# A change to a kernel

A Trainium2 kernel in raw Bass. Each change is traced through the code before it is run; then its result is given, and at the end why.

## The inputs

From the reference program:

~~~python
kernel_name = 'mk_conv_preact_d2_conv_nchw256_r2_c597e8'
~~~

The reference program's inputs, by name, type and shape:

~~~text
x: float32 [4, 128, 112, 112]
L0_conv_ln_gamma: float32 [128]
L0_conv_ln_beta: float32 [128]
L0_conv_w_qkv: float32 [384, 128]
L0_conv_b_qkv: float32 [384]
L0_conv_w_out: float32 [128, 128]
L0_conv_b_out: float32 [128]
L1_conv_Wqkv: float32 [128, 384]
L1_conv_bqkv: float32 [384]
L1_conv_dw_w: float32 [128, 1, 3, 3]
L1_conv_dw_b: float32 [128]
L1_conv_Wproj: float32 [128, 128]
L1_conv_bproj: float32 [128]
L1_conv_bn1_g: float32 [128]
L1_conv_bn1_b: float32 [128]
L1_conv_bn1_m: float32 [128]
L1_conv_bn1_v: float32 [128]
L1_conv_alpha1: float32 [1]
L1_conv_Wfc1: float32 [128, 1024]
L1_conv_bfc1: float32 [1024]
L1_conv_Wfc2: float32 [1024, 128]
L1_conv_bfc2: float32 [128]
L1_conv_bn2_g: float32 [128]
L1_conv_bn2_b: float32 [128]
L1_conv_bn2_m: float32 [128]
L1_conv_bn2_v: float32 [128]
L1_conv_alpha2: float32 [1]
~~~

## The kernel

This version passes the check below. Parts that the changes do not touch are left out, as marked.

~~~python
from contextlib import ExitStack
import numpy as np
import concourse.bass as bass
from concourse import mybir
F32 = mybir.dt.float32
BF16 = mybir.dt.bfloat16
ALU = mybir.AluOpType
ACT = mybir.ActivationFunctionType
AX = mybir.AxisListType
P = 128
NIMG, C, H, W = 4, 128, 112, 112
HW = H * W
WIN, NH, HD = 8, 8, 16
STRIP_ROWS = WIN
STRIPS = H // STRIP_ROWS
STRIP = STRIP_ROWS * W
GROUP_PAIRS = (4, 3)
GROUP_FIRST = (0, 4)
GROUPS = 2 * STRIPS
QUADS = 4
VCOLS = 2 * (HD + 1)
BLOCK_ROWS = 4
BLOCK = BLOCK_ROWS * W
BLOCKS = H // BLOCK_ROWS
CM = 1024
NF = CM // P
QW = W + 2
KV_TILES = STRIP // P
KV_CHUNKS = ((0, 2), (2, 2), (4, 2), (6, 1))
# ... lines 30 to 47 stand in the diff
        cm = sb("cm", [P, len(CMATS), P])
        w1 = sb("w1", [P, CM])
        w2 = sb("w2", [P, NF, P])
# ... lines 51 to 57 stand in the diff
        mv = sb("mv", [P, 2])
        gmv = sb("gmv", [P, 2])
        gdev = sb("gdev", [P, 2])
# ... lines 61 to 67 stand in the diff
        def wmat(name):
            return wm[:, WMATS.index(name), :]
        def cmat(name):
            return cm[:, CMATS.index(name), :]
        PAR = ["bq_s", "bk_lo", "bk_hi", "s1", "B1", "cb", "s2", "B2", "r1", "r2"]
        def par_(name):
            k = PAR.index(name)
            return par[:, k:k + 1]
        stack_b = ExitStack()
        xg = sb("xg", [P, 2, 512], F32, stack_b)
        lnst = sb("lnst", [P, 2, 4, 6], F32, stack_b)
        lnmv = sb("lnmv", [P, 2, 4, 2], F32, stack_b)
        lnve = sb("lnve", [P, 2, 4], F32, stack_b)
# ... lines 81 to 92 stand in the diff
        ob = sb("ob", [P, 2, 512], F32, stack_b)
        stack_b.close()
# ... lines 95 to 98 left out
        krel = sb("krel", [P, 2, 2, P], F32, stack_c)
        tb = sb("tb", [P, BLOCK], F32, stack_c)
# ... lines 101 to 106 stand in the diff
        bank = [ctx.enter_context(nc.psum_tensor(f"bank{n}", [P, 512], F32)) for n in range(8)]
        consts_loaded = sem("consts_loaded")
        x_loaded = sem("x_loaded")
        ones_set = sem("ones_set")
        waits_passed = sem("waits_passed")
        consts_cast = sem("consts_cast")
# ... lines 113 to 130 left out
        lnrs_ready = sem("lnrs_ready")
        xc_ready = sem("xc_ready")
        xnt_mm = sem("xnt_mm")
        xn_ready = sem("xn_ready")
        q_mm = sem("q_mm")
        q_ready = sem("q_ready")
        k_mm = sem("k_mm")
        k_ready = sem("k_ready")
        v_mm = sem("v_mm")
        v_ready = sem("v_ready")
        qk16_ready = sem("qk16_ready")
        smax_mm = sem("smax_mm")
        max_ready = sem("max_ready")
        mt_mm = sem("mt_mm")
        mt_ready = sem("mt_ready")
        st_mm = sem("st_mm")
        prob_ready = sem("prob_ready")
        pv_mm = sem("pv_mm")
        rden_ready = sem("rden_ready")
        oh_ready = sem("oh_ready")
        ot_mm = sem("ot_mm")
        ot_ready = sem("ot_ready")
        out_mm = sem("out_mm")
        ob_ready = sem("ob_ready")
        x1_ready = sem("x1_ready")
# ... lines 156 to 158 left out
        lq_ready = sem("lq_ready")
# ... lines 160 to 177 left out
        NCONST = 8
        def windows(s, gg):
            w0, n = 2 * GROUP_FIRST[gg], 2 * GROUP_PAIRS[gg]
            a = ximg[:, bass.ds(s * STRIP, STRIP)]
            return a.rearrange("p (r w c) -> p w r c", r=WIN, w=W // WIN)[:, w0:w0 + n]
# ... lines 183 to 200 stand in the diff
                    step(i * BLOCKS + s * 2 + bb, s, s * 2 + bb, bb,
                         isinstance(s, int) and s == STRIPS - 1 and bb == 1)
            strip(0)
            with eng.Fori(1, STRIPS - 1) as s:
                strip(s)
            strip(STRIPS - 1)
        def hold(eng):
            eng.sem_inc(waits_passed, 1)
        block = ctx.enter_context(nc.Block())
# ... lines 210 to 217 stand in the diff
            def store(i, b, bb, B):
                sp.wait_ge(y_ready, B + 1)
                sp.dma_start(out_d[bass.ds(i, 1), :, bass.ds(b * BLOCK, BLOCK)].rearrange("a p n -> p (a n)"),
                             yb[:, bb, :]).then_inc(y_stored[bb], 16)
            with sp.Fori(0, NIMG - 1) as i:
                def strip(s, last):
                    for bb in range(2):
                        store(i, s * 2 + bb, bb, i * BLOCKS + s * 2 + bb)
                    if last:
                        for bb in range(2):
                            sp.wait_ge(y_stored[bb], (i + 1) * (16 * STRIPS))
                    sp.dma_start(ximg[:, bass.ds(s * STRIP, STRIP)],
                                 x_d[bass.ds(i + 1, 1), :, bass.ds(s * STRIP, STRIP)]
                                 .rearrange("a p n -> p (a n)")).then_inc(x_loaded, 16)
                with sp.Fori(0, STRIPS - 1) as s:
                    strip(s, False)
                strip(STRIPS - 1, True)
            with sp.Fori(0, STRIPS) as s:
                for bb in range(2):
                    store(NIMG - 1, s * 2 + bb, bb, (NIMG - 1) * BLOCKS + s * 2 + bb)
            for bb in range(2):
                sp.wait_ge(y_stored[bb], 16 * NIMG * STRIPS)
        @block.gpsimd
        def _(pool):
            g = nc.gpsimd
# ... lines 243 to 249 stand in the diff
            def gn_coef(n):
                pool.wait_ge(gvar_ready, n + 1)
                hold(pool)
                g.tensor_tensor(gcoef[:, 0:1], gdev[:, 1:2], neghalf[:, 0:1], ALU.pow).then_inc(grs_ready, 1)
                pool.wait_ge(grs_ready, n + 1)
                hold(pool)
                g.tensor_scalar(gcoef[:, 1:2], gmv[:, 0:1], -1.0, gcoef[:, 0:1], ALU.mult, ALU.mult)\
                    .then_inc(gcoef_ready, 1)
            def ln_rstd(G, gg):
                n = GROUP_PAIRS[gg]
                pool.wait_ge(lnmv_ready, G + 1)
                hold(pool)
                g.tensor_scalar_add(lnve[:, gg, 0:n], lnmv[:, gg, 0:n, 1], LN_EPS).then_inc(lnve_ready, 1)
# ... lines 263 to 295 stand in the diff
                g.memset(qv[:, 0:1, :], 0.0)
                g.memset(qv[:, H + 1:H + 2, :], 0.0)
# ... lines 298 to 301 left out
        def _(act):
            a = nc.scalar
            act.wait_ge(par_ready, 1)
            def xn_evac(G, gg):
                n = P * GROUP_PAIRS[gg]
                act.wait_ge(xnt_mm, G + 1)
                a.activation(xn[:, gg, 0:n], bank[5][:, 0:n], ACT.Identity, bias=v("beta"),
                             scale=v("gamma")).then_inc(xn_ready, 1)
# ... lines 310 to 354 stand in the diff
                group_loop(act, i, step, prologue, epilogue)
                act.wait_ge(pad_ready, i + 1)
                def krel_evac(K, cc, n):
                    act.wait_ge(kv_ready, K + 1)
                    a.activation(krel[:, cc % 2, 0:n, :], kv[:, cc % 2, 0:n, 0, :], ACT.Relu)\
                        .then_inc(krel_ready, 1)
                def strip_c(s, first):
                    for bb in range(2):
                        B = i * BLOCKS + s * 2 + bb
                        act.wait_ge(lq_mm, B + 1)
# ... lines 365 to 371 stand in the diff
                            act.wait_ge(ctx_mm, K - 1)
                        krel_evac(K, cc, n)
                strip_c(0, True)
                with act.Fori(1, STRIPS) as s:
                    strip_c(s, False)
                act.wait_ge(mtap_mm, i + 1)
                for t in range(3):
                    m = a.activation(mtap[:, 3 * t:3 * t + 3, :],
                                     bank[t][:, 0:3 * P].rearrange("p (t o) -> p t o", o=P), ACT.Copy)
                m.then_inc(mtap_ready, 1)
                def step_d(B, s, b, bb, last):
                    for j in range(NF):
                        act.wait_ge(h_mm, B * NF + j + 1)
                        a.activation(hb[:, j, :], bank[j % 4][:, 0:BLOCK], ACT.Gelu,
                                     bias=fc1b[:, j:j + 1]).then_inc(h_ready, 1)
                block_loop(act, i, step_d)
# ... lines 388 to 396 stand in the diff
            d.tensor_tensor(par_("bk_lo"), v("bk"), v("mask_lo"), ALU.mult)
# ... lines 398 to 404 stand in the diff
                    d.memset(vx[64 * s:64 * s + 64, b, :, :, c:c + 1], 1.0)
            dve.wait_ge(par_chain, 2)
            d.tensor_tensor(par_("r1"), par_("r1"), v("g1"), ALU.mult)
            d.tensor_tensor(par_("r2"), par_("r2"), v("g2"), ALU.mult).then_inc(par_chain, 1)
            dve.wait_ge(par_chain, 3)
            d.tensor_tensor(par_("B1"), v("m1"), par_("r1"), ALU.mult)
            d.tensor_tensor(par_("B2"), v("m2"), par_("r2"), ALU.mult)
            d.tensor_tensor(par_("s1"), par_("r1"), v("a1"), ALU.add)
            d.tensor_tensor(par_("s2"), par_("r2"), v("a2"), ALU.add).then_inc(par_chain, 1)
            dve.wait_ge(par_chain, 4)
            d.tensor_tensor(par_("B1"), v("b1"), par_("B1"), ALU.subtract)
            d.tensor_tensor(par_("B2"), v("b2"), par_("B2"), ALU.subtract)
            dve.wait_ge(cb_mm, 1)
            d.tensor_tensor(par_("cb"), bank[7][:, 0:1], v("bproj"), ALU.add).then_inc(par_ready, 1)
            dve.wait_ge(par_ready, 1)
            def group_norm(n):
                dve.wait_ge(gst_ready, n + 1)
                hold(dve)
# ... lines 423 to 428 left out
                d.tensor_tensor(gdev[:, 0:1], gdev[:, 0:1], gdev[:, 0:1], ALU.mult).then_inc(gdev_ready, 1)
                dve.wait_ge(gvar_mm, n + 1)
                d.scalar_tensor_tensor(gdev[:, 1:2], bank[7][:, 2:3], GN_EPS, gmv[:, 1:2], ALU.add,
                                       ALU.add).then_inc(gvar_ready, 1)
            def gn_apply(G, s, gg):
                d.tensor_scalar(by_window(xg[:, gg, :], gg), windows(s, gg), gcoef[:, 0:1],
                                gcoef[:, 1:2], ALU.mult, ALU.add).then_inc(xg_ready, 1)
            def ln_stats(G, gg):
# ... lines 437 to 443 stand in the diff
                for t in range(n):
                    m = d.bn_aggr(lnmv[:, gg, t, :], lnst[:, gg, t, :])
                m.then_inc(lnmv_ready, 1)
            def ln_norm(G, gg):
# ... lines 448 to 503 stand in the diff
                for h in range(2):
# ... lines 505 to 527 stand in the diff
                hold(dve)
                with dve.Fori(0, GROUPS) as h:
                    d.bn_stats(gstats[:, bass.ds(h, 1), :].rearrange("p a c -> p (a c)"),
# ... lines 531 to 534 left out
                hold(dve)
                group_loop(dve, i, step, prologue, epilogue)
                group_norm(i * 2 + 1)
                dve.wait_ge(gcoef_ready, i * 2 + 2)
                hold(dve)
                def norm_strip(s, sp):
                    d.tensor_scalar(tst[:, sp, :], ximg[:, bass.ds(s * STRIP, STRIP)], gcoef[:, 0:1],
                                    gcoef[:, 1:2], ALU.mult, ALU.add).then_inc(tst_ready, 1)
                def strip_c(s, first):
                    for cc, (_, n) in enumerate(KV_CHUNKS):
                        K = (i * STRIPS + s) * len(KV_CHUNKS) + cc
                        dve.wait_ge(kv_mm, K + 1)
                        if not (first and cc < 2):
                            dve.wait_ge(ctx_mm, K - 1)
                        src = bank[2 + cc % 2][:, 0:2 * P * n].rearrange("p (t c) -> p t c", c=2 * P)
                        bias = cm[:, CMATS.index("bias_lk"):CMATS.index("bias_lk") + 2, :]\
                            .rearrange("p (a b) c -> p a (b c)", a=1).to_broadcast([P, n, 2 * P])
                        d.tensor_tensor(kv[:, cc % 2, 0:n].rearrange("p t b c -> p t (b c)"), src, bias,
                                        ALU.add).then_inc(kv_ready, 1)
# ... lines 554 to 565 left out
                dve.wait_ge(ctx_mm, (i + 1) * (STRIPS * len(KV_CHUNKS)))
                d.tensor_tensor(ctxt[:], bank[6][:, 0:P], cmat("cmask"), ALU.mult).then_inc(ctxt_ready, 1)
                def mix(B, b, bb):
                    d.tensor_scalar(tb[:], ximg[:, bass.ds(b * BLOCK, BLOCK)], gcoef[:, 0:1],
                                    gcoef[:, 1:2], ALU.mult, ALU.add).then_inc(tb_ready, 1)
                    dve.wait_ge(tb_ready, B + 1)
                    dve.wait_ge(conv_mm, B + 1)
                    d.scalar_tensor_tensor(zb[:], bank[4 + bb][:, 0:BLOCK], par_("cb"), tb[:], ALU.add,
                                           ALU.add).then_inc(zb_ready, 1)
                    dve.wait_ge(zb_ready, B + 1)
                    d.tensor_scalar(t1[:, bb, :], zb[:], par_("s1"), par_("B1"), ALU.mult, ALU.add)\
                        .then_inc(t1_ready, 1)
                def step_d(B, s, b, bb, last):
                    if not last:
                        mix(B + 1, b + 1, 1 - bb)
                    dve.wait_ge(ff_mm, B + 1)
                    d.scalar_tensor_tensor(z2[:], bank[6 + bb][:, 0:BLOCK], v("bfc2"), t1[:, bb, :],
                                           ALU.add, ALU.add).then_inc(z2_ready, 1)
                    dve.wait_ge(z2_ready, B + 1)
                    d.tensor_scalar(z3[:], z2[:], par_("s2"), par_("B2"), ALU.mult, ALU.add)\
                        .then_inc(t2_ready, 1)
                    if not (isinstance(b, int) and b < 2):
                        dve.wait_ge(y_stored[bb], (i * STRIPS + s) * 16)
                    dve.wait_ge(t2_ready, B + 1)
                    d.tensor_tensor(yb[:, bb, :], z3[:], ximg[:, bass.ds(b * BLOCK, BLOCK)],
                                    ALU.add).then_inc(y_ready, 1)
                mix(i * BLOCKS, 0, 0)
                block_loop(dve, i, step_d)
        @block.tensor
# ... lines 595 to 601 stand in the diff
                pe.wait_ge(gmv_ready, n + 1)
                mm(bank[7][:, 0:2], cmat("gmat"), mv[:], start=True, stop=True).then_inc(gmean_mm, 1)
                pe.wait_ge(gdev_ready, n + 1)
                mm(bank[7][:, 2:3], cmat("gmat"), gdev[:, 0:1], start=True, stop=True).then_inc(gvar_mm, 1)
# ... lines 606 to 714 stand in the diff
                group_loop(pe, i, step, prologue, epilogue)
                group_norm(i * 2 + 1)
                pe.wait_ge(ob_ready, (i + 1) * GROUPS)
                def lq(s, sp, bb):
                    B = i * BLOCKS + s * 2 + bb
                    mm(bank[4 + bb][:, 0:BLOCK], wmat("lwq"), tst[:, sp, bb * BLOCK:(bb + 1) * BLOCK],
                       start=True, stop=True).then_inc(lq_mm, 1)
                def lkv(sp, cc):
                    t0, n = KV_CHUNKS[cc]
                    for t in range(n):
                        m = mm(bank[2 + cc % 2][:, 2 * P * t:2 * P * t + 2 * P],
                               tst[:, sp, P * (t0 + t):P * (t0 + t) + P],
# ... lines 727 to 729 left out
                def context(K, cc, first=False, last=False):
# ... lines 731 to 736 left out
                def strip_c(s, sp, first):
                    K0 = (i * STRIPS + s) * len(KV_CHUNKS)
                    pe.wait_ge(tst_ready, i * STRIPS + s + 1)
                    for bb in range(2):
                        if not first:
                            pe.wait_ge(lq_ready, i * BLOCKS + s * 2 + bb - 1)
# ... lines 743 to 764 left out
                pe.wait_ge(lq_ready, (i + 1) * BLOCKS)
                pe.wait_ge(mtap_ready, i + 1)
                def conv(B, b, bb):
                    for t, (dy, dx) in enumerate(TAPS):
                        src = qimg[:, bass.ds(b * (BLOCK_ROWS * QW) + dy * QW, BLOCK_ROWS * QW)]\
# ... lines 770 to 772 left out
                def fc1(B, bb, j):
                    pe.wait_ge(h_ready, B * NF + j - 3) if j >= 4 else None
                    mm(bank[j % 4][:, 0:BLOCK], w1[:, P * j:P * j + P], t1[:, bb, :], start=True,
                       stop=True).then_inc(h_mm, 1)
                def fc2(B, bb, j):
                    pe.wait_ge(h_ready, B * NF + j + 1)
                    m = mm(bank[6 + bb][:, 0:BLOCK], w2[:, j, :], hb[:, j, :], start=(j == 0),
# ... lines 780 to 783 left out
                def step_d(B, s, b, bb, last):
# ... lines 785 to 789 left out
                    if not last:
                        conv(B + 1, b + 1, 1 - bb)
                    for j in range(NF - LAG, NF):
# ... lines 793 to 799 stand in the diff
    grp = np.arange(P) // (C // 32)
# ... lines 801 to 810 stand in the diff
    import concourse.bacc as _bacc
    from concourse.bass_utils import run_bass_kernel_spmd as _run
    a = {k: np.asarray(t) for k, t in inputs.items()}
    eye, gmat, cmask, sel, mask_lo, mask_hi = _constants()
    o = _HEAD_ORDER
    wqkv, bqkv = a["L0_conv_w_qkv"], a["L0_conv_b_qkv"]
    lw, lb = a["L1_conv_Wqkv"], a["L1_conv_bqkv"]
    col = {
        "gamma": a["L0_conv_ln_gamma"], "beta": a["L0_conv_ln_beta"], "bq": bqkv[0:C][o],
        "bk": bqkv[C:2 * C][o], "bout": a["L0_conv_b_out"], "dwb": a["L1_conv_dw_b"],
        "bproj": a["L1_conv_bproj"], "g1": a["L1_conv_bn1_g"], "b1": a["L1_conv_bn1_b"],
        "m1": a["L1_conv_bn1_m"], "v1": a["L1_conv_bn1_v"], "a1": np.broadcast_to(a["L1_conv_alpha1"], (C,)),
# ... lines 823 to 838 stand in the diff
        "x_in": a["x"].reshape(NIMG, C, HW),
        "vec_in": vec,
        "fc1b_in": a["L1_conv_bfc1"].reshape(NF, P).T,
        "dw_in": a["L1_conv_dw_w"].reshape(C, 9),
        "wm_in": np.stack([wmats[n] for n in WMATS], axis=1),
# ... lines 844 to 849 stand in the diff
    args = [nc.dram_tensor(k, t.shape, mybir.dt.from_np(t.dtype), kind="ExternalInput").ap()
            for k, t in arrays.items()]
    args.append(nc.dram_tensor("y_out", (NIMG, C, HW), F32, kind="ExternalOutput").ap())
    build(nc, *args)
    r = _run(nc, [arrays], core_ids=[0])
    return r.results[0]["y_out"].reshape(NIMG, C, H, W)
~~~

## The check

Each version is built for the chip and then run in the instruction-level simulator with its race detector on. The run must end, and the outputs must be finite and agree with the reference within bounds. A version can fail by a data race, a semaphore race, a deadlock, NaN or inf, wrong values, a read of memory that it has not written, or a refusal by the build. The simulator fills memory that was never written with NaN and refuses most reads of bytes that still belong to an earlier tile.

## Change 1, to the kernel above

~~~diff
--- before.py
+++ after.py
@@ -30,18 +30,18 @@
 TAPS = [(dy, dx) for dy in range(3) for dx in range(3)]
 GN_EPS, LN_EPS, BN_EPS = 1e-5, 1e-5, 1e-5
 VEC = ["gamma", "beta", "bq", "bk", "bout", "dwb", "bproj", "g1", "b1", "m1", "v1", "a1", "bfc2",
-       "g2", "b2", "m2", "v2", "a2", "mask_lo", "mask_hi"]
+       "g2", "b2", "m2", "v2", "a2", "mask_lo", "mask_hi", "bv", "blq"]
 NVEC = len(VEC)
 WMATS = ["wq", "wk", "wv", "wout", "lwq", "lwk", "lwv", "wproj"]
-CMATS = ["ident", "gmat", "cmask", "sel", "bias_v", "bias_lk", "bias_lv"]
-def build(nc, x_d, vec_d, fc1b_d, dw_d, wm_d, cm_d, w1_d, w2_d, out_d):
+CMATS = ["ident", "gmat", "cmask", "bias_lk", "bias_lv"]
+def build(nc, x_d, vec_d, fc1b_d, dw_d, wm_d, cm_d, w1_d, w2_d, sel_d, out_d):
     with ExitStack() as ctx:
         def sb(name, shape, dt=F32, stack=ctx):
             return stack.enter_context(nc.sbuf_tensor(name, shape, dt))
         def sem(name):
             return ctx.enter_context(nc.semaphore(name))
         ximg = sb("ximg", [P, HW])
-        vec = sb("vec", [P, NVEC + 1])
+        vec = sb("vec", [P, NVEC])
         fc1b = sb("fc1b", [P, NF])
         dw = sb("dw", [P, 9])
         wm = sb("wm", [P, len(WMATS), P])
@@ -51,7 +51,7 @@
         wp9 = sb("wp9", [P, 9, P])
         mtap = sb("mtap", [P, 9, P])
         ident16 = sb("ident16", [P, P], BF16)
-        sel16 = sb("sel16", [P, P], BF16)
+        sel16 = sb("sel16", [32, 16, P], BF16)
         neghalf = sb("neghalf", [P, 4])
         par = sb("par", [P, 16])
         gstats = sb("gstats", [P, GROUPS, 6])
@@ -61,7 +61,8 @@
         gcoef = sb("gcoef", [P, 4])
         ctxt = sb("ctxt", [P, P])
         vx = sb("vx", [P, 2, 8, QUADS, VCOLS])
-        mx = sb("mx", [P, 2, 4, QUADS, 32], BF16)
+        qbd = sb("qbd", [P, 2, 8, QUADS, 64])
+        mx = sb("mx", [P, 2, 32], BF16)
         def v(name, n=1):
             k = VEC.index(name)
             return vec[:, k:k + n]
@@ -81,12 +82,11 @@
         lnrs = sb("lnrs", [P, 2, 4], F32, stack_b)
         xc = sb("xc", [P, 2, 512], F32, stack_b)
         xn = sb("xn", [P, 2, 512], F32, stack_b)
-        qh = sb("qh", [P, 2, 512], F32, stack_b)
         kx = sb("kx", [P, 2, 8, 2, 64], F32, stack_b)
-        q16 = sb("q16", [P, 2, 512], BF16, stack_b)
+        q16 = sb("q16", [P, 2, 8, QUADS, 64], BF16, stack_b)
         k16 = sb("k16", [P, 2, 8, 2, 64], BF16, stack_b)
-        mt16 = sb("mt16", [P, 2, 512], BF16, stack_b)
-        prob = sb("prob", [P, QUADS, 512], F32, stack_b)
+        mt16 = sb("mt16", [32, 2, P], BF16, stack_b)
+        prob = sb("prob", [P, 8, QUADS, 64], F32, stack_b)
         rden = sb("rden", [P, 2, 4, 8], F32, stack_b)
         oh = sb("oh", [P, 2, 512], F32, stack_b)
         ot = sb("ot", [P, 2, 512], F32, stack_b)
@@ -101,6 +101,7 @@
         zb = sb("zb", [P, BLOCK], F32, stack_c)
         t1 = sb("t1", [P, 2, BLOCK], F32, stack_c)
         hb = sb("hb", [P, NF, BLOCK], F32, stack_c)
+        sel_f = hb[0:32, :, :].rearrange("p a b -> p (a b)")[:, 0:16 * P]
         z2 = sb("z2", [P, BLOCK], F32, stack_c)
         z3 = sb("z3", [P, BLOCK], F32, stack_c)
         yb = sb("yb", [P, 2, BLOCK], F32, stack_c)
@@ -183,18 +184,18 @@
         def by_window(t, gg):
             n = 2 * GROUP_PAIRS[gg]
             return t[:, 0:64 * n].rearrange("p (w r c) -> p w r c", r=WIN, c=WIN)
-        def group_loop(eng, i, step, prologue=None, epilogue=None):
-            if prologue:
-                prologue(i * GROUPS)
-            for gg in range(2):
-                step(i * GROUPS + gg, 0, gg, gg == 0, False)
+        def group_loop(eng, i, step, prologue, epilogue):
+            prologue(i * GROUPS)
+            def strip(s, g0):
+                for gg in range(2):
+                    def near(k, g=g0 + gg if g0 is not None else None):
+                        return g is None or 0 <= g + k < GROUPS
+                    step(i * GROUPS + s * 2 + gg, s, gg, near)
+            strip(0, 0)
             with eng.Fori(1, STRIPS - 1) as s:
-                for gg in range(2):
-                    step(i * GROUPS + s * 2 + gg, s, gg, False, False)
-            for gg in range(2):
-                step(i * GROUPS + 2 * (STRIPS - 1) + gg, STRIPS - 1, gg, False, gg == 1)
-            if epilogue:
-                epilogue(i * GROUPS)
+                strip(s, None)
+            strip(STRIPS - 1, GROUPS - 2)
+            epilogue(i * GROUPS)
         def block_loop(eng, i, step):
             def strip(s):
                 for bb in range(2):
@@ -210,8 +211,8 @@
         @block.sync
         def _(sp):
             for dst, src in ((vec, vec_d), (fc1b, fc1b_d), (dw, dw_d), (wm, wm_d), (cm, cm_d),
-                             (w1, w1_d), (w2, w2_d)):
-                sp.dma_start(dst[:], src).then_inc(consts_loaded, 16)
+                             (w1, w1_d), (w2, w2_d), (sel_f, sel_d)):
+                sp.dma_start(dst[:] if dst is not sel_f else sel_f, src).then_inc(consts_loaded, 16)
             for s in range(STRIPS):
                 sp.dma_start(ximg[:, s * STRIP:(s + 1) * STRIP],
                              x_d[0, :, s * STRIP:(s + 1) * STRIP]).then_inc(x_loaded, 16)
@@ -243,7 +244,8 @@
             g.memset(neghalf[:], -0.5).then_inc(ones_set, 1)
             g.memset(vx[:], 0.0).then_inc(ones_set, 1)
             g.memset(mx[:], 0.0).then_inc(ones_set, 1)
-            pool.wait_ge(ones_set, 3)
+            g.memset(qbd[:], 0.0).then_inc(ones_set, 1)
+            pool.wait_ge(ones_set, 4)
             pool.wait_ge(par_sq, 2)
             g.tensor_tensor(par_("r1"), par_("s1"), neghalf[:, 0:1], ALU.pow).then_inc(par_chain, 1)
             g.tensor_tensor(par_("r2"), par_("s2"), neghalf[:, 0:1], ALU.pow).then_inc(par_chain, 1)
@@ -263,33 +265,25 @@
                 pool.wait_ge(lnve_ready, G + 1)
                 g.tensor_tensor(lnrs[:, gg, 0:n], lnve[:, gg, 0:n], neghalf[:, 0:n], ALU.pow)\
                     .then_inc(lnrs_ready, 1)
-            def cast_qk(G, gg):
-                n = GROUP_PAIRS[gg]
-                pool.wait_ge(q_ready, G + 1)
-                hold(pool)
-                g.tensor_copy(q16[:, gg, 0:P * n], qh[:, gg, 0:P * n])
-                pool.wait_ge(k_ready, G + 1)
-                hold(pool)
-                g.tensor_copy(k16[:, gg, 0:2 * n], kx[:, gg, 0:2 * n]).then_inc(qk16_ready, 1)
             def prologue(G):
                 ln_rstd(G, 0)
-                cast_qk(G, 0)
+                ln_rstd(G + 1, 1)
             def residual(G, s, gg):
                 pool.wait_ge(ob_ready, G + 1)
                 hold(pool)
                 xw = windows(s, gg)
                 g.tensor_tensor(xw, xw, by_window(ob[:, gg, :], gg), ALU.add).then_inc(x1_ready, 1)
-            def step(G, s, gg, first, last):
-                if not last:
-                    ln_rstd(G + 1, 1 - gg)
-                if not first:
-                    residual(G - 1, *((s - 1, 1) if gg == 0 else (s, 0)))
-                if not last:
-                    cast_qk(G + 1, 1 - gg)
+            def step(G, s, gg, near):
+                if near(-2):
+                    residual(G - 2, s - 1, gg)
+                if near(2):
+                    ln_rstd(G + 2, gg)
+            def epilogue(G0):
+                for gg in range(2):
+                    residual(G0 + GROUPS - 2 + gg, STRIPS - 1, gg)
             with pool.Fori(0, NIMG) as i:
                 gn_coef(i * 2)
-                group_loop(pool, i, step, prologue,
-                           lambda G0: residual(G0 + GROUPS - 1, STRIPS - 1, 1))
+                group_loop(pool, i, step, prologue, epilogue)
                 pool.wait_ge(x1_ready, (i + 1) * GROUPS)
                 hold(pool)
                 qv = qimg[:].rearrange("p (r c) -> p r c", c=QW)
@@ -310,45 +304,50 @@
             def qk_evac(G, gg):
                 n = P * GROUP_PAIRS[gg]
                 act.wait_ge(q_mm, G + 1)
-                a.activation(qh[:, gg, 0:n], bank[5][:, 0:n], ACT.Identity, bias=par_("bq_s"),
-                             scale=float(HD) ** -0.5).then_inc(q_ready, 1)
+                for j in range(QUADS):
+                    r = slice(32 * j, 32 * j + 32)
+                    m = a.activation(qbd[r, gg, 0:n // 64, j, :],
+                                     bank[4][r, 0:n].rearrange("p (w q) -> p w q", q=64), ACT.Identity,
+                                     bias=par_("bq_s")[r], scale=float(HD) ** -0.5)
+                m.then_inc(q_ready, 1)
                 act.wait_ge(k_mm, G + 1)
-                kp = bank[4][:, 0:n].rearrange("p (w k) -> p w k", k=64)
+                kp = bank[5][:, 0:n].rearrange("p (w k) -> p w k", k=64)
                 a.activation(kx[:, gg, 0:n // 64, 0, :], kp, ACT.Identity, bias=par_("bk_lo"),
                              scale=v("mask_lo"))
                 a.activation(kx[:, gg, 0:n // 64, 1, :], kp, ACT.Identity, bias=par_("bk_hi"),
                              scale=v("mask_hi")).then_inc(k_ready, 1)
-            def exps(G, gg, first):
-                n = P * GROUP_PAIRS[gg]
-                if not first:
-                    act.wait_ge(pv_mm, G)
-                act.wait_ge(st_mm, G + 1)
-                for j in range(QUADS):
-                    e = a.activation(prob[:, j, 0:n], bank[j][:, 0:n], ACT.Exp)
-                e.then_inc(prob_ready, 1)
+            def exps(G, gg):
+                for b in range(GROUP_PAIRS[gg]):
+                    if b % 2 == 0:
+                        act.wait_ge(st_mm, G * 2 + 1 + b // 2)
+                    m = a.activation(prob[:, 2 * b:2 * b + 2].rearrange("p w j q -> p (w j q)"), bank[b][:],
+                                     ACT.Exp)
+                m.then_inc(prob_ready, 1)
             def ot_evac(G, gg):
                 n = P * GROUP_PAIRS[gg]
                 act.wait_ge(ot_mm, G + 1)
-                a.activation(ot[:, gg, 0:n], bank[5][:, 0:n], ACT.Copy).then_inc(ot_ready, 1)
+                a.activation(ot[:, gg, 0:n], bank[4][:, 0:n], ACT.Identity, bias=v("bv")).then_inc(ot_ready, 1)
             def ob_evac(G, gg):
                 n = P * GROUP_PAIRS[gg]
                 act.wait_ge(out_mm, G + 1)
-                a.activation(ob[:, gg, 0:n], bank[4][:, 0:n], ACT.Identity, bias=v("bout"))\
+                a.activation(ob[:, gg, 0:n], bank[5][:, 0:n], ACT.Identity, bias=v("bout"))\
                     .then_inc(ob_ready, 1)
             def prologue(G):
                 xn_evac(G, 0)
                 qk_evac(G, 0)
-            def step(G, s, gg, first, last):
-                if not first:
+                xn_evac(G + 1, 1)
+            def step(G, s, gg, near):
+                if near(-2):
+                    ob_evac(G - 2, gg)
+                if near(1):
+                    qk_evac(G + 1, 1 - gg)
+                exps(G, gg)
+                if near(2):
+                    xn_evac(G + 2, gg)
+                if near(-1):
                     ot_evac(G - 1, 1 - gg)
-                if not last:
-                    xn_evac(G + 1, 1 - gg)
-                exps(G, gg, first)
-                if not first:
-                    ob_evac(G - 1, 1 - gg)
-                if not last:
-                    qk_evac(G + 1, 1 - gg)
             def epilogue(G0):
+                ob_evac(G0 + GROUPS - 2, 0)
                 ot_evac(G0 + GROUPS - 1, 1)
                 ob_evac(G0 + GROUPS - 1, 1)
             with act.Fori(0, NIMG) as i:
@@ -365,7 +364,7 @@
                         rows = qimg[:, bass.ds((s * 2 + bb) * (BLOCK_ROWS * QW) + QW, BLOCK_ROWS * QW)]
                         a.activation(rows.rearrange("p (r c) -> p r c", c=QW)[:, :, 1:W + 1],
                                      bank[4 + bb][:, 0:BLOCK].rearrange("p (r c) -> p r c", c=W),
-                                     ACT.Relu, bias=vec[:, NVEC:NVEC + 1]).then_inc(lq_ready, 1)
+                                     ACT.Relu, bias=v("blq")).then_inc(lq_ready, 1)
                     for cc, (_, n) in enumerate(KV_CHUNKS):
                         K = (i * STRIPS + s) * len(KV_CHUNKS) + cc
                         if not (first and cc < 2):
@@ -388,9 +387,9 @@
         @block.vector
         def _(dve):
             d = nc.vector
-            dve.wait_ge(consts_loaded, 16 * 7)
+            dve.wait_ge(consts_loaded, 16 * NCONST)
             d.tensor_copy(ident16[:], cmat("ident"))
-            d.tensor_copy(sel16[:], cmat("sel")).then_inc(consts_cast, 1)
+            d.tensor_copy(sel16[:].rearrange("p a b -> p (a b)"), sel_f).then_inc(consts_cast, 1)
             for t in range(9):
                 d.tensor_scalar(wp9[:, t, :], wmat("wproj"), dw[:, t:t + 1], None, ALU.mult)
             d.tensor_scalar(par_("bq_s"), v("bq"), float(HD) ** -0.5, None, ALU.mult)
@@ -398,7 +397,7 @@
             d.tensor_tensor(par_("bk_hi"), v("bk"), v("mask_hi"), ALU.mult)
             d.tensor_scalar(par_("s1"), v("v1"), BN_EPS, None, ALU.add).then_inc(par_sq, 1)
             d.tensor_scalar(par_("s2"), v("v2"), BN_EPS, None, ALU.add).then_inc(par_sq, 1)
-            dve.wait_ge(ones_set, 3)
+            dve.wait_ge(ones_set, 4)
             for s in range(2):
                 c = (HD + 1) * s + HD
                 for b in range(2):
@@ -437,7 +436,7 @@
                 n = GROUP_PAIRS[gg]
                 dve.wait_ge(xt_mm, G + 1)
                 for t in range(n):
-                    m = d.bn_stats(lnst[:, gg, t, :], bank[4][:, P * t:P * t + P])
+                    m = d.bn_stats(lnst[:, gg, t, :], bank[5][:, P * t:P * t + P])
                 m.then_inc(lnst_ready, 1)
                 dve.wait_ge(lnst_ready, G + 1)
                 hold(dve)
@@ -448,56 +447,51 @@
                 n = GROUP_PAIRS[gg]
                 dve.wait_ge(lnrs_ready, G + 1)
                 for t in range(n):
-                    m = d.tensor_scalar(xc[:, gg, P * t:P * t + P], bank[4][:, P * t:P * t + P],
+                    m = d.tensor_scalar(xc[:, gg, P * t:P * t + P], bank[5][:, P * t:P * t + P],
                                         lnmv[:, gg, t, 0:1], lnrs[:, gg, t:t + 1], ALU.subtract, ALU.mult)
                 m.then_inc(xc_ready, 1)
             def v_evac(G, gg):
                 n = GROUP_PAIRS[gg]
                 dve.wait_ge(v_mm, G + 1)
                 for w2 in range(2):
-                    rows = slice(64 * w2, 64 * w2 + 64)
                     for s in range(2):
-                        src = bank[5][rows, 0:P * n].rearrange("p (t j s d) -> p t j s d", j=QUADS, s=2,
-                                                               d=HD)[:, :, :, s, :]
-                        bias = cmat("bias_v")[rows].rearrange("p (t j s d) -> p t j s d", t=1, j=QUADS, s=2,
-                                                              d=HD)[:, :, :, s, :]
+                        src = bank[4][64 * w2:64 * w2 + 64, 0:P * n]\
+                            .rearrange("p (t j s d) -> p t j s d", j=QUADS, s=2, d=HD)[:, :, :, s, :]
                         dst = vx[64 * s:64 * s + 64, gg, w2:2 * n:2, :, (HD + 1) * s:(HD + 1) * s + HD]
-                        m = d.tensor_tensor(dst, src, bias.to_broadcast([64, n, QUADS, HD]), ALU.add)
+                        m = d.tensor_copy(dst, src)
                 m.then_inc(v_ready, 1)
+            def cast_qk(G, gg):
+                n = GROUP_PAIRS[gg]
+                dve.wait_ge(q_ready, G + 1)
+                d.tensor_copy(q16[:, gg, 0:2 * n], qbd[:, gg, 0:2 * n])
+                dve.wait_ge(k_ready, G + 1)
+                d.tensor_copy(k16[:, gg, 0:2 * n], kx[:, gg, 0:2 * n]).then_inc(qk16_ready, 1)
             def maxima(G, gg):
-                n = GROUP_PAIRS[gg]
                 dve.wait_ge(smax_mm, G + 1)
-                for j in range(QUADS):
-                    m = d.tensor_reduce(mx[:, gg, 0:n, j, 0:2],
-                                        bank[j][:, 0:P * n].rearrange("p (t s k) -> p t s k", s=2, k=64),
-                                        AX.X, ALU.max)
+                for b in range(GROUP_PAIRS[gg]):
+                    m = d.tensor_reduce(mx[:, gg, 8 * b:8 * b + 8],
+                                        bank[b][:].rearrange("p (e k) -> p e k", k=64), AX.X, ALU.max)
                 m.then_inc(max_ready, 1)
             def mt_evac(G, gg):
-                n = P * GROUP_PAIRS[gg]
                 dve.wait_ge(mt_mm, G + 1)
-                d.tensor_copy(mt16[:, gg, 0:n], bank[4][:, 0:n // 2].bitcast(BF16)).then_inc(mt_ready, 1)
-            def normalise(G, gg):
-                n = GROUP_PAIRS[gg]
-                dve.wait_ge(pv_mm, G + 1)
-                def part(h):
-                    k = min(2, n - 2 * h)
-                    return k, bank[6 + h][:, 0:k * QUADS * VCOLS].rearrange("p (t e c) -> p t e c", e=8, c=HD + 1)
-                for h in range(2):
-                    k, src = part(h)
-                    m = d.reciprocal(rden[:, gg, 2 * h:2 * h + k, :], src[:, :, :, HD])
-                m.then_inc(rden_ready, 1)
-                dve.wait_ge(rden_ready, G + 1)
-                for h in range(2):
-                    k, src = part(h)
-                    r = rden[:, gg, 2 * h:2 * h + k, :].unsqueeze(3).to_broadcast([P, k, 8, HD])
-                    dst = oh[:, gg, 2 * P * h:2 * P * h + P * k].rearrange("p (t e c) -> p t e c", e=8, c=HD)
-                    m = d.tensor_tensor(dst, src[:, :, :, 0:HD], r, ALU.mult)
-                m.then_inc(oh_ready, 1)
+                d.tensor_copy(mt16[:, gg, :], bank[4][0:32, 0:64].bitcast(BF16)).then_inc(mt_ready, 1)
+            def normalise(G, gg, h):
+                k = min(2, GROUP_PAIRS[gg] - 2 * h)
+                dve.wait_ge(pv_mm, G * 2 + 1 + h)
+                src = bank[6 + h][:, 0:k * QUADS * VCOLS].rearrange("p (t e c) -> p t e c", e=8, c=HD + 1)
+                d.reciprocal(rden[:, gg, 2 * h:2 * h + k, :], src[:, :, :, HD]).then_inc(rden_ready, 1)
+                dve.wait_ge(rden_ready, G * 2 + 1 + h)
+                r = rden[:, gg, 2 * h:2 * h + k, :].unsqueeze(3).to_broadcast([P, k, 8, HD])
+                dst = oh[:, gg, 2 * P * h:2 * P * h + P * k].rearrange("p (t e c) -> p t e c", e=8, c=HD)
+                d.tensor_tensor(dst, src[:, :, :, 0:HD], r, ALU.mult).then_inc(oh_ready, 1)
             def prologue(G):
                 gn_apply(G, 0, 0)
                 gn_apply(G + 1, 0, 1)
                 ln_stats(G, 0)
                 ln_norm(G, 0)
+                ln_stats(G + 1, 1)
+                cast_qk(G, 0)
+                ln_norm(G + 1, 1)
                 v_evac(G, 0)
             def strip_stats(s, G):
                 dve.wait_ge(x1_ready, G)
@@ -505,23 +499,28 @@
                     src = ximg[:, bass.ds(s * STRIP + h * BLOCK, BLOCK)]
                     m = d.bn_stats(gstats[:, bass.ds(s * 2 + h, 1), :].rearrange("p a c -> p (a c)"), src)
                 return m
-            def step(G, s, gg, first, last):
-                if not last:
-                    ln_stats(G + 1, 1 - gg)
+            def step(G, s, gg, near):
+                if near(2):
+                    gn_apply(G + 2, s + 1, gg)
                 maxima(G, gg)
-                if not last:
-                    ln_norm(G + 1, 1 - gg)
-                if not first:
-                    normalise(G - 1, 1 - gg)
+                if near(-1):
+                    normalise(G - 1, 1 - gg, 0)
                 mt_evac(G, gg)
-                if not last:
+                if near(-1):
+                    normalise(G - 1, 1 - gg, 1)
+                if near(2):
+                    ln_stats(G + 2, gg)
+                if near(1):
+                    cast_qk(G + 1, 1 - gg)
+                if near(2):
+                    ln_norm(G + 2, gg)
+                if near(1):
                     v_evac(G + 1, 1 - gg)
-                if gg == 1 and not (isinstance(s, int) and s == 0):
+                if gg == 1 and near(-2):
                     strip_stats(s - 1, G - 1)
-                if not (isinstance(s, int) and s == STRIPS - 1):
-                    gn_apply(G + 2, s + 1, gg)
             def epilogue(G0):
-                normalise(G0 + GROUPS - 1, 1)
+                normalise(G0 + GROUPS - 1, 1, 0)
+                normalise(G0 + GROUPS - 1, 1, 1)
                 strip_stats(STRIPS - 1, G0 + GROUPS).then_inc(gst_ready, 1)
             with dve.Fori(0, NIMG) as i:
                 dve.wait_ge(x_loaded, (i + 1) * (16 * STRIPS))
@@ -595,7 +594,7 @@
         def _(pe):
             mm = nc.tensor.matmul
             tr = nc.tensor.transpose
-            pe.wait_ge(consts_loaded, 16 * 7)
+            pe.wait_ge(consts_loaded, 16 * NCONST)
             pe.wait_ge(consts_cast, 1)
             mm(bank[7][:, 0:1], wmat("wproj"), v("dwb"), start=True, stop=True).then_inc(cb_mm, 1)
             def group_norm(n):
@@ -606,109 +605,124 @@
             def ln_transpose(G, gg):
                 pe.wait_ge(xg_ready, G + 1)
                 for t in range(GROUP_PAIRS[gg]):
-                    m = tr(bank[4][:, P * t:P * t + P], xg[:, gg, P * t:P * t + P], cmat("ident"))
+                    m = tr(bank[5][:, P * t:P * t + P], xg[:, gg, P * t:P * t + P], cmat("ident"))
                 m.then_inc(xt_mm, 1)
             def ln_back(G, gg):
                 pe.wait_ge(xc_ready, G + 1)
                 for t in range(GROUP_PAIRS[gg]):
                     m = tr(bank[5][:, P * t:P * t + P], xc[:, gg, P * t:P * t + P], cmat("ident"))
                 m.then_inc(xnt_mm, 1)
-            def project(G, gg):
+            def project_q(G, gg):
                 n = P * GROUP_PAIRS[gg]
                 pe.wait_ge(xn_ready, G + 1)
-                mm(bank[5][:, 0:n], wmat("wq"), xn[:, gg, 0:n], start=True, stop=True).then_inc(q_mm, 1)
-                mm(bank[4][:, 0:n], wmat("wk"), xn[:, gg, 0:n], start=True, stop=True).then_inc(k_mm, 1)
-                pe.wait_ge(q_ready, G + 1)
+                mm(bank[4][:, 0:n], wmat("wq"), xn[:, gg, 0:n], start=True, stop=True).then_inc(q_mm, 1)
+            def project_k(G, gg):
+                n = P * GROUP_PAIRS[gg]
+                mm(bank[5][:, 0:n], wmat("wk"), xn[:, gg, 0:n], start=True, stop=True).then_inc(k_mm, 1)
+            def project_v(G, gg):
                 for t in range(GROUP_PAIRS[gg]):
-                    m = mm(bank[5][:, P * t:P * t + P], xn[:, gg, P * t:P * t + P], wmat("wv"),
+                    m = mm(bank[4][:, P * t:P * t + P], xn[:, gg, P * t:P * t + P], wmat("wv"),
                            start=True, stop=True)
                 m.then_inc(v_mm, 1)
             def score_rows(G, gg):
                 pe.wait_ge(qk16_ready, G + 1)
                 for w in range(2 * GROUP_PAIRS[gg]):
-                    t, w2 = w // 2, w % 2
-                    for j in range(QUADS):
-                        r = slice(32 * j, 32 * j + 32)
-                        m = mm(bank[j][64 * w2:64 * w2 + 64, P * t:P * t + P],
-                               q16[r, gg, 64 * w:64 * w + 64],
-                               k16[r, gg, w, :, :].rearrange("p s k -> p (s k)"), start=True, stop=True)
+                    for jj in range(2):
+                        c = 256 * (w % 2) + P * jj
+                        m = mm(bank[w // 2][:, c:c + P],
+                               q16[:, gg, w, 2 * jj:2 * jj + 2, :].rearrange("p j q -> p (j q)"),
+                               k16[:, gg, w, :, :].rearrange("p s k -> p (s k)"), start=True, stop=True)
                 m.then_inc(smax_mm, 1)
-            def score_cols(G, gg):
-                n = GROUP_PAIRS[gg]
+            def transpose_maxima(G, gg):
                 pe.wait_ge(max_ready, G + 1)
-                b4 = bank[4][:, 0:256].bitcast(BF16)
-                for t in range(n):
-                    m = tr(b4[:, P * t:P * t + P], mx[:, gg, t].rearrange("p j c -> p (j c)"), ident16[:])
-                m.then_inc(mt_mm, 1)
-            def score_cols2(G, gg):
-                n = GROUP_PAIRS[gg]
-                pe.wait_ge(mt_ready, G + 1)
-                for j in range(QUADS):
-                    r = slice(32 * j, 32 * j + 32)
-                    mm(bank[j][:, 0:P * n], sel16[r, :], mt16[r, gg, 0:P * n], start=True, stop=True,
-                       skip_group_check=True)
-                for w in range(2 * n):
-                    for j in range(QUADS):
-                        r = slice(32 * j, 32 * j + 32)
-                        m = mm(bank[j][:, 64 * w:64 * w + 64],
-                               kx[r, gg, w, :, :].rearrange("p s k -> p (s k)"),
-                               qh[r, gg, 64 * w:64 * w + 64], start=False, stop=True,
-                               skip_group_check=True)
+                tr(bank[4][0:32, 0:64].bitcast(BF16), mx[:, gg, :], ident16[:]).then_inc(mt_mm, 1)
+            def score_cols(G, gg, h):
+                for w in range(4 * h, min(4 * h + 4, 2 * GROUP_PAIRS[gg])):
+                    c = 256 * (w % 2)
+                    for jj in range(2):
+                        mm(bank[w // 2][:, c + P * jj:c + P * jj + P], sel16[:, 2 * w + jj, :], mt16[:, gg, :],
+                           start=(jj == 0), stop=True, skip_group_check=True)
+                    m = mm(bank[w // 2][:, c:c + 256], kx[:, gg, w, :, :].rearrange("p s k -> p (s k)"),
+                           qbd[:, gg, w, :, :].rearrange("p j q -> p (j q)"), start=False, stop=True,
+                           skip_group_check=True)
                 m.then_inc(st_mm, 1)
-            def attend(G, gg):
-                pe.wait_ge(prob_ready, G + 1)
-                for w in range(2 * GROUP_PAIRS[gg]):
+            def attend(G, gg, h):
+                for w in range(4 * h, min(4 * h + 4, 2 * GROUP_PAIRS[gg])):
                     t, w2 = w // 2, w % 2
                     for j in range(QUADS):
                         c = (t % 2) * QUADS * VCOLS + j * VCOLS
-                        m = mm(bank[6 + t // 2][64 * w2:64 * w2 + 64, c:c + VCOLS],
-                               prob[:, j, 64 * w:64 * w + 64], vx[:, gg, w, j, :], start=True, stop=True)
+                        m = mm(bank[6 + h][64 * w2:64 * w2 + 64, c:c + VCOLS], prob[:, w, j, :],
+                               vx[:, gg, w, j, :], start=True, stop=True)
                 m.then_inc(pv_mm, 1)
             def out_transpose(G, gg):
-                pe.wait_ge(oh_ready, G + 1)
+                pe.wait_ge(oh_ready, G * 2 + 2)
                 for t in range(GROUP_PAIRS[gg]):
-                    m = tr(bank[5][:, P * t:P * t + P], oh[:, gg, P * t:P * t + P], cmat("ident"))
+                    m = tr(bank[4][:, P * t:P * t + P], oh[:, gg, P * t:P * t + P], cmat("ident"))
                 m.then_inc(ot_mm, 1)
             def out_project(G, gg):
                 n = P * GROUP_PAIRS[gg]
                 pe.wait_ge(ot_ready, G + 1)
-                mm(bank[4][:, 0:n], wmat("wout"), ot[:, gg, 0:n], start=True, stop=True).then_inc(out_mm, 1)
+                mm(bank[5][:, 0:n], wmat("wout"), ot[:, gg, 0:n], start=True, stop=True).then_inc(out_mm, 1)
             def prologue(G):
                 ln_transpose(G, 0)
                 ln_back(G, 0)
-                project(G, 0)
-            def step(G, s, gg, first, last):
+                project_q(G, 0)
+                project_k(G, 0)
+                pe.wait_ge(k_ready, G + 1)
+                project_v(G, 0)
+                ln_transpose(G + 1, 1)
+                ln_back(G + 1, 1)
+            def step(G, s, gg, near):
                 ng = 1 - gg
-                if not first:
+                if near(-1):
                     pe.wait_ge(prob_ready, G)
                 score_rows(G, gg)
-                if not last:
-                    ln_transpose(G + 1, ng)
-                if not first:
+                if near(1):
+                    pe.wait_ge(xn_ready, G + 2)
+                if near(-2):
+                    out_project(G - 2, gg)
+                if near(1):
+                    if not near(-2):
+                        pe.wait_ge(v_ready, G + 1)
+                    project_q(G + 1, ng)
+                    if near(-2):
+                        pe.wait_ge(ob_ready, G - 1)
+                    project_k(G + 1, ng)
+                if near(-1):
+                    pe.wait_ge(prob_ready, G)
                     pe.wait_ge(v_ready, G)
-                    attend(G - 1, ng)
-                    pe.wait_ge(v_ready, G + 1)
+                    if near(-2):
+                        pe.wait_ge(oh_ready, G * 2 - 2)
+                    attend(G - 1, ng, 0)
+                if near(1):
+                    pe.wait_ge(q_ready, G + 2)
+                else:
+                    pe.wait_ge(ot_ready, G - 1)
+                transpose_maxima(G, gg)
+                if near(-1):
+                    attend(G - 1, ng, 1)
+                if near(2):
+                    pe.wait_ge(k_ready, G + 2)
+                    ln_transpose(G + 2, gg)
+                pe.wait_ge(mt_ready, G + 1)
+                score_cols(G, gg, 0)
+                if near(1):
+                    project_v(G + 1, ng)
+                score_cols(G, gg, 1)
+                if near(2):
+                    ln_back(G + 2, gg)
+                if near(-1):
+                    if near(1):
+                        pe.wait_ge(v_ready, G + 2)
                     out_transpose(G - 1, ng)
-                if not last:
-                    pe.wait_ge(xc_ready, G + 2)
-                score_cols(G, gg)
-                if not last:
-                    if not first:
-                        pe.wait_ge(ot_ready, G)
-                    else:
-                        pe.wait_ge(v_ready, G + 1)
-                    ln_back(G + 1, ng)
-                score_cols2(G, gg)
-                if not first:
-                    out_project(G - 1, ng)
-                if not last:
-                    if not first:
-                        pe.wait_ge(ob_ready, G)
-                    project(G + 1, ng)
             def epilogue(G0):
                 G = G0 + GROUPS - 1
-                attend(G, 1)
+                out_project(G - 1, 0)
+                pe.wait_ge(prob_ready, G + 1)
+                attend(G, 1, 0)
+                attend(G, 1, 1)
                 out_transpose(G, 1)
+                pe.wait_ge(ob_ready, G)
                 out_project(G, 1)
             with pe.Fori(0, NIMG) as i:
                 group_norm(i * 2)
@@ -793,7 +807,6 @@
                         fc2(B, bb, j)
                 conv(i * BLOCKS, 0, 0)
                 block_loop(pe, i, step_d)
-NVEC_LBQ = NVEC
 _HEAD_ORDER = np.concatenate([np.arange(HD) + HD * (j + 4 * s) for j in range(QUADS) for s in range(2)])
 def _constants():
     eye = np.eye(P, dtype=np.float32)
@@ -801,10 +814,9 @@
     gmat = (grp[:, None] == grp[None, :]).astype(np.float32) * np.float32(0.25)
     head = np.arange(P) // HD
     cmask = (head[:, None] == head[None, :]).astype(np.float32) * np.float32(HD ** -0.5)
-    sel = np.zeros((P, P), np.float32)
-    for j in range(QUADS):
-        for s in range(2):
-            sel[32 * j + s, 64 * s:64 * s + 64] = -1.0
+    sel = np.zeros((32, 16, P), np.float32)
+    for r in range(32):
+        sel[r, r // 2, 64 * (r % 2):64 * (r % 2) + 64] = -1.0
     mask_lo = ((np.arange(P) // HD) % 2 == 0).astype(np.float32)
     return eye, gmat, cmask, sel, mask_lo, np.float32(1) - mask_lo
 def kernel(**inputs):
@@ -823,16 +835,16 @@
         "bfc2": a["L1_conv_bfc2"], "g2": a["L1_conv_bn2_g"], "b2": a["L1_conv_bn2_b"],
         "m2": a["L1_conv_bn2_m"], "v2": a["L1_conv_bn2_v"],
         "a2": np.broadcast_to(a["L1_conv_alpha2"], (C,)), "mask_lo": mask_lo, "mask_hi": mask_hi,
+        "bv": bqkv[2 * C:][o], "blq": lb[0:C],
     }
-    vec = np.stack([col[n] for n in VEC] + [lb[0:C]], axis=1)
+    vec = np.stack([col[n] for n in VEC], axis=1)
     wmats = {
         "wq": wqkv[0:C][o].T, "wk": wqkv[C:2 * C][o].T, "wv": wqkv[2 * C:][o].T,
         "wout": a["L0_conv_w_out"][:, o].T, "lwq": lw[:, 0:C], "lwk": lw[:, C:2 * C],
         "lwv": lw[:, 2 * C:], "wproj": a["L1_conv_Wproj"],
     }
     cmats = {
-        "ident": eye, "gmat": gmat, "cmask": cmask, "sel": sel,
-        "bias_v": np.broadcast_to(bqkv[2 * C:][o], (P, C)),
+        "ident": eye, "gmat": gmat, "cmask": cmask,
         "bias_lk": np.broadcast_to(lb[C:2 * C], (P, C)), "bias_lv": np.broadcast_to(lb[2 * C:], (P, C)),
     }
     arrays = {
@@ -844,6 +856,7 @@
         "cm_in": np.stack([cmats[n] for n in CMATS], axis=1),
         "w1_in": a["L1_conv_Wfc1"],
         "w2_in": a["L1_conv_Wfc2"].reshape(NF, P, C).transpose(1, 0, 2),
+        "sel_in": sel.reshape(32, 16 * P),
     }
     arrays = {k: np.ascontiguousarray(t) for k, t in arrays.items()}
     nc = _bacc.Bacc("TRN2", target_bir_lowering=False, num_devices=1)
~~~

### Trace

1. Hunks in order.
- Constants: VEC gains `bv` and `blq`; CMATS shrinks to 5; `sel_d` is a new input.
- Buffers: `sel16` [32,16,P]; new `qbd`; smaller `mx` and `mt16`; `q16` and `prob` reshaped; `qh` gone; `sel_f` is a view of `hb`.
- `group_loop` passes `near(k)` and runs two groups ahead.
- Sync loads 8 constants.
- Pool: memset `qbd`, `ones_set` 4, casts removed, `residual` delayed to G-2.
- ACT: q into `qbd` from bank 4, k from bank 5, `exps` per pair, `ot`/`ob` banks swapped.
- DVE: casts, `maxima`, `mt_evac`, split `normalise`, new step order.
- PE: rows, transpose, columns, attend in halves, new order.
- Host: new `sel`, vectors.

2. Constants. Eight DMAs give 128 on `consts_loaded`, and `NCONST = 8` asks for 128. `sel_f` is [32, 2048] inside 3584 elements per partition of `hb`. DVE casts it before any stack_b write of its own, and ACT starts behind `par_ready`. The alias closes at that wait.

3. Space. `qbd` adds 16384 B, `q16` 6144, `sel16` 3840; `qh` (4096), two `cm` slots (1024) and most of `mx` and `mt16` go. The full total needs left-out declarations, so it is not formed.

4. Score layout. For window w and half jj, row scores go to `bank[w // 2]`, column 256(w%2)+128jj, with partitions (j,q) and columns (s,k). `maxima` index is 8b+4(w%2)+2jj+s = 4w+2jj+s = r. Host `sel[r, r // 2, 64 * (r % 2)...]` gives r//2 = 2w+jj and r%2 = s, which matches `sel16[:, 2 * w + jj, :]`. For w=5, jj=1, s=1: r=23, slot 11. The block-diagonal `qbd` keeps zeros off quadrant j from the memset, waited through `ones_set` 4 and `par_ready`.

5. PSUM bits. For w even, jj=0 starts and clears the bank's bits; jj=1 overwrites at clear bits; the 256-column product adds. For w odd, the start clears bits again, but w even is already complete and data stays. This agrees with the Trainium skill's PSUM page: `first_mm` clears bits, not data. The transpose writes bank 4, 32 partitions, 128 bf16 in 64 words, even and aligned.

6. Does bank 4 stay ordered? Step G: `project_q(G+1)` follows `ot_ready` G-1 inside `out_project(G-2)`, or `v_ready` G+1 early. `transpose_maxima` waits `q_ready` G+2; at group 27 it waits `ot_ready` G-1, the read of `out_transpose(25)`. `project_v` follows `mt_ready`; `out_transpose` follows `v_ready` G+2. Ordered.

7. Bank 5: `out_project(G-2)` is behind `xn_ready` G+2; `project_k` behind `ob_ready` G-1; `ln_transpose(G+2)` behind `k_ready` G+2; `ln_back` behind `xc_ready`. At 27, `qk16_ready` 28 covers the k read. In the epilogue `ot_ready` 27 comes from ACT after `ob_evac(25)`. Ordered.

8. Banks 0-3 and `prob`: `score_rows` waits `prob_ready` G. `exps` waits `st_mm` G*2+1+b//2, matching two increments a group, and `attend(G-1)` is earlier on PE, whose matmuls complete in program order. Banks 6 and 7: `oh_ready` G*2-2 equals both halves of group G-2. These counts agree at G=2 (value 2) and G=27 (52).

9. Deadlock. At middle G, ACT `ob_evac(G-2)` needs `out_project`, which needs only the previous ACT step; `qk_evac(G+1)` frees `transpose_maxima`; Pool `residual(G-2)` then `ln_rstd(G+2)` feeds `ln_norm`; `strip_stats(s-1, G-1)` wants 2s residuals, done in Pool's step G. No cycle.

10. Values. `bv` moved after normalisation is exact in effect, since each softmax row is divided by its own sum, and `ot` partitions carry the `_HEAD_ORDER` channels that `bv` uses. The rounded bf16 maximum is subtracted equally in numerator and denominator.

11. `ob` reuse. `ob_evac(G-2)` writes `ob[:, gg]`, last read by Pool `residual(G-4)`. ACT waits only `out_mm`. Is there a path from Pool? In the middle, Pool step G-2 runs `residual(G-4)` and then `ln_rstd(G)`. Each Q7 core does its share in order, so `lnrs_ready` G+1 implies that the read finished; DVE, PE and ACT follow it through `xc_ready`. For group 25 (written at step 27), `residual(23)` is followed by `ln_rstd(27)`. Ordered.

12. Tail: `ob_evac(26)` writes `ob[:, 0]`; its reader `residual(24)` is in Pool step 26. There `near(2)` is 28 < 28, false, so no `ln_rstd` follows. The remaining Pool signal is `x1_ready` 25. Who waits for it before ACT's write?
- ACT epilogue: `act.wait_ge(out_mm, G + 1)`, value 27.
- PE epilogue: `out_project(G - 1, 0)` waits `ot_ready` 27.
- ACT `ot_evac(26)` waits `ot_mm` 27; PE `out_transpose(26)` waits `oh_ready` 54.
- DVE step 27 runs `normalise(26, 1)` before `strip_stats(12, 26)`, the first wait for `x1_ready` 26. The last earlier one is step 25, value 24, covering residuals 22 and 23.
The removed Pool `cast_qk` used to supply this edge through `qk16_ready`. `hold` only increments `waits_passed`, and no printed line waits on that. So nothing orders Pool's read of `ob[:, 0]` for group 24 against ACT's write for group 26.

13. Neighbour case: `ob_evac(27)` against `residual(25)`. DVE's epilogue `normalise(27)` comes after the step 27 wait for `x1_ready` 26, and PE and ACT follow `oh_ready` 56. That one is ordered, so the hole is group 26 alone, in each image.

14. Weighing. Counts, layouts, banks and deadlock order hold. The hole in step 12 is a missing edge on every schedule, though a long stretch of time usually separates the accesses, so values would probably be right. A detector that follows semaphores should report it in the first image. The forecast is a data race on `ob`, with doubt only about a late-tail edge in unseen lines or the detector's strictness.

Verdict before the run: it fails with a data race (chance of passing: 22 in 100).

### Result

The version failed with a data race.

~~~text
RaceCondition: Single-core race (core 0)
WRITE(ob) without proper synchronization with prior op READ(ob) which is Pool instruction #95, but this WRITE is only synchronized with Pool instructions through #94.
Prior Instruction I-305 :  PL TensorTensor out=[dt.float32@ximg_set+10752:[[12544, 128], [8, 8], [112, 8], [1, 8]]] in=[dt.float32@ximg_set+10752:[[12544, 128], [8, 8], [112, 8], [1, 8]], dt.float32@ob_set:[[1024, 128], [1, 512]]] op=AluOpType.add  update:S[x1_ready]++1
Current Instruction I-536 : ACT Activation wait:S[out_mm]>=R[Activation_tmp_520] out=[dt.float32@ob_set:[[1024, 128], [1, 512]]] in=[dt.float32@bank5_set:[[512, 128], [1, 512]], dt.float32@vec_set+4:[[22, 128], [1, 1]], 1, 0] func=ActivationFunctionType.Identity  update:S[ob_ready]++1
~~~

## Trying a fix

Step 12 found this. `ximg_set+10752` is strip 12, hence `residual(24)`, Pool #95 reading `ob[:, 0]`; I-536 is ACT's epilogue write for group 26, covered only through #94. ACT must see `x1_ready` reach `G0 + GROUPS - 3`, 25 in the first image, beforehand.

~~~diff
--- before.py
+++ after.py
@@ -348,4 +348,5 @@
                     ot_evac(G - 1, 1 - gg)
             def epilogue(G0):
+                act.wait_ge(x1_ready, G0 + GROUPS - 3)
                 ob_evac(G0 + GROUPS - 2, 0)
                 ot_evac(G0 + GROUPS - 1, 1)
~~~

The 25th increment in each image is `residual(24)`, so the write gains its missing edge. Pool needs only `ob_ready` for group 24, set in ACT step 26, so no cycle arises. Later increments follow the counted ones on Pool. Group 27 is already ordered by DVE's wait for 26. Doubt remains about later phases and later images, which the stopped run had not reached, and about the final values. Chance of passing: 87 in 100.

The patched version passed the check.

The pass confirms the missing edge: this one wait was the only edit. It does not prove other sizes, and the patched version was not run on a chip. The patch cures the fault and adds only needed order; ACT can no longer write group 26's `ob` while `residual(24)` runs. "Pool needs only `ob_ready`" holds for that residual; `ln_rstd(27)`, earlier on Pool, also waits for `lnmv_ready`. ACT need not wait itself: DVE could instead wait for the same count before its `normalise(26, 0, 1)`; that was not run.

## Why change 1 failed

The deciding rule, from the Trainium skill's architecture page, is that engines synchronise only through semaphores. Before the change, Pool's `cast_qk(G + 1, 1 - gg)` came after `residual` in every step but the first, which has no `residual`, and the last, so the half's next writer waited behind it. A chip has no such edge either, so a late Pool could add overwritten values. That was not run on a chip.

The trace in hindsight. Steps 11 to 13 decided it and hold. The report came only at the tail, which fits step 11's order for the middle groups, and the patched version passed with no further wait, which fits step 13's claim that group 26 alone was open. The failing run settles step 14's doubt about an edge in unseen lines: there is none. In step 9, "needs only the previous ACT step" is too narrow, since PE first passes `score_rows`, which waits for `qk16_ready` from DVE; the absence of a cycle stands. Step 3 left the space total open because declarations are left out; the version was built and ran, so space did not stop it.

To carry over. When an engine's work is removed or moved in a software pipeline, check for each buffer it uses which signal, raised by a compute instruction or a drain of that engine at or after its last use, the next writer waits for, directly or through other engines. Repeat this in the last steps, where guards such as `near(2)` drop that signal.
